# A change to a kernel

A Trainium2 kernel in raw Bass. Each change is traced through the code before it is run; then its result is given, and at the end why.

## The inputs

From the reference program:

~~~python
kernel_name = 'mk_perceiver_d2_seqx_r8_e2c65c'
~~~

The reference program's inputs, by name, type and shape:

~~~text
x: float32 [4, 128, 128]
ctx_1024: float32 [4, 2048, 128]
L0_xattn_Wq: float32 [128, 128]
L0_xattn_bq: float32 [128]
L0_xattn_Wk: float32 [128, 128]
L0_xattn_bk: float32 [128]
L0_xattn_Wv: float32 [128, 128]
L0_xattn_bv: float32 [128]
L0_xattn_Wo: float32 [128, 128]
L0_xattn_bo: float32 [128]
L0_attn_W_in: float32 [128, 512]
L0_attn_conv_w: float32 [256, 1, 4]
L0_attn_conv_b: float32 [256]
L0_attn_W_x: float32 [256, 40]
L0_attn_W_dt: float32 [8, 256]
L0_attn_b_dt: float32 [256]
L0_attn_A_log: float32 [256, 16]
L0_attn_D: float32 [256]
L0_attn_W_out: float32 [256, 128]
L0_ffn_w_gate: float32 [512, 128]
L0_ffn_w_up: float32 [512, 128]
L0_ffn_w_down: float32 [128, 512]
L1_xattn_Wg: float32 [128, 128]
L1_xattn_bg: float32 [128]
L1_xattn_Wo: float32 [128, 128]
L1_xattn_bo: float32 [128]
L1_attn_w_qkv: float32 [384, 128]
L1_attn_w_proj: float32 [128, 128]
L1_attn_b_proj: float32 [128]
L1_attn_rel_bias_table: float32 [32, 16]
L1_ffn_W1: float32 [512, 128]
L1_ffn_b1: float32 [512]
L1_ffn_W2: float32 [128, 512]
L1_ffn_b2: float32 [128]
~~~

## The kernel

This version passes the check below. Parts that the changes do not touch are left out, as marked.

~~~python
from contextlib import ExitStack
import concourse.bass as bass
from concourse import mybir
ALU = mybir.AluOpType
ACT = mybir.ActivationFunctionType
F32 = mybir.dt.float32
BF16 = mybir.dt.bfloat16
AX = mybir.AxisListType.X
P = 128
NB = 4
D = 128
T = NB * P
NH, HD = 16, 8
HG = 4
NG = NH // HG
# ... lines 16 to 18 left out
NS = 16
DTR = 8
CONV = 4
INNER = 512
IC = INNER // P
NDA = 4
# ... lines 25 to 34 left out
COLS = [("bq", 1), ("bk", 1), ("bv", 1), ("head_mask", HG), ("conv_b", DH), ("b_dt", DH), ("d_skip", DH),
        ("a_log", DH * NS), ("b1", IC), ("bg", 1), ("one_hot", BC), ("woT", D), ("head_rows", D)]
# ... lines 37 to 42 left out
def due(t, stage):
    b = (t - stage) // NG
    return b if (t - stage) % NG == 0 and 0 <= b < NB else None
STEPS = NG * (NB - 1) + TURN + 1, 4 * NB
BY_PE = tuple(range(5, NS, 2))
WEIGHTS = 9
LAST_TURN, LAST_QK = 2, 6
CHANNELS = {17: [(0, 0)], 18: [(0, 1)], 23: [(0, "gates"), (1, "gates")], 25: [(1, 0), (1, 1)]}
FILLS = {"early_in": 20, "bc_parts": 16, "hidden": 12, "hidden_rest": 12, "swiglu_out": 4}
SSM_GROUPS = [(0, 2, [(0, 0), (0, 2 * P)], (1, 0)), (2, 3, [(2, 0), (2, P)], (2, 2 * P)),
              (3, 4, [(3, 0), (5, 0)], (4, 0))]
def places(fields):
    at, out = 0, {}
# ... lines 56 to 59 left out
def two_layers(nc, early, cols, late, rows, ctx_T, taps, ctx, out):
    st = ExitStack()
    with st:
# ... lines 63 to 75 left out
        def C(name, i=0, n=1):
            return cols_sb[:, co[name][0] + i:co[name][0] + i + n]
        def L(name):
            return late_sb[:, la[name][0]:la[name][1]]
        def row(name):
            return rows_sb[:, ROWS.index(name), :]
# ... lines 82 to 87 left out
        X = [E("x").rearrange("p (b d) -> p b d", b=NB)]
        X += [sb(f"x{i}", [P, NB, D])[:, :, :] for i in range(1, 7)]
# ... lines 90 to 102 left out
        k_groups = sb("k_groups", [P, NG, T])
        v_heads = sb("v_heads", [P, NB, HG, NG, HG, HD])
        neg_max = sb("neg_max", [P, 4, HG])
        probs = sb("probs", [P, 4, HG, P])
# ... lines 107 to 128 left out
        decay = turn("ssm", [NDA, T])
        wz = turn("heads", [2, HG, NG, HG, HD], at=used["ssm"])
# ... lines 131 to 143 left out
        state = turn("ssm", [3, T], at=loop_at)
        c_sb = turn("ssm", [2, T])
        read = turn("ssm", [3, T])
        skip = turn("skip", [DH, P], at=loop_at + 12 * T)
        y2 = turn("ssm", [DH, T])
        du_T = turn("ssm", [NB, DH, P])
        du_B = turn("ssm", [NB, DH, P])
        b_tok = sb("b_tok", [P, NB, NS])
# ... lines 152 to 154 left out
        w_tmp = sb("w_tmp", [P, INNER])
        q_heads = turn("heads", [HG, T], at=8960)
        probs_T = turn("heads", [2 * NG, HG, P])
# ... lines 158 to 164 left out
        q_mul = sb("q_mul", [P, NB])
        q_gate = sb("q_gate", [P, NB])
        q_up = sb("q_up", [P, NB])
        q_rnd = turn("swiglu", [NB, D])
        xq = sb("xq", [P, NB, D], BF16)
# ... lines 170 to 175 left out
        h_mul = sb("h_mul", [P, NB])
        h_out = sb("h_out", [P, NB])
        h_rnd = turn("swiglu", [NB, INNER])
        hq = turn("swiglu", [NB, INNER], BF16)
        hq_T = turn("swiglu", [NB, IC, P], BF16)
        neg_biased = turn("self", [3, HG, P])
# ... lines 182 to 197 left out
        neg_round = sb("neg_round", [P, 1])
        rng = sb("rng", [P, 2, 2])
        zs = sb("zs", [P, 2, 8])
        t1 = turn("mlp", [T])
        t2 = turn("mlp", [T])
        h_T = turn("mlp", [IC, T])
        h_r1 = turn("mlp", [IC, T])
        h_r2 = turn("mlp", [IC, T])
        h_q = turn("mlp", [IC, T], BF16)
# ... lines 207 to 212 stand in the diff
            return n - sum(m < n for m in BY_PE)
        def late_proj(b):
            return bank[b - 2][:, 0:P]
        def sums_bank(v):
            return bank[2 if v == 2 * NB - 1 else 7]
        def turned_xn(n, b):
            at = bank[[7 - b % 2 * 4, 6 if b else 7, 5 + b % 2, 7 if b == 3 else b][n]]
            return at[:, 3 * P:4 * P] if n == 1 else at[:, b * P:b * P + P]
        def turned_xq(b):
            return bank[0 if b % 2 else 7][:, 0:P // 2].bitcast(BF16)
        def kv_bank(v, i):
            return bank[4 if v == 0 and i == 1 else 6]
        def v_tok_at(v):
            return bank[6 if v else 4][:, 2 * P:3 * P]
        names = """taps_in early_in cols_in late_in rows_in bias_out bias_in stored consts ones_set eps_set act_step dve_step
            pool_step w_red w_diag w_all w_scaled w_quant bias_vec bias_sb ln_mv ln_rstd xn xnT xnT_sb x_ready
# ... lines 229 to 235 stand in the diff
        ctx_T_in = [sem(f"s_ctx_T_in{b}") for b in range(NB)]
        ctx_T_rest_in = sem("s_ctx_T_rest_in")
        ctx_in = [sem(f"s_ctx_in{b}") for b in range(NB)]
        def done(ins, name):
            return ins.then_inc(S[name], 1)
        block = st.enter_context(nc.Block())
        @block.sync
        def _(sp_):
            sp_.dma_start(early_sb[:, :], early).then_inc(S["early_in"], 16)
            for half, here in ((slice(0, NC // 2), ctx_T_in[0]), (slice(NC // 2, NC), ctx_T_rest_in)):
# ... lines 246 to 249 left out
            sp_.dma_start(rows_sb[:, :, :].rearrange("p r d -> p (r d)"),
                          rows.partition_broadcast(P)).then_inc(S["rows_in"], 16)
# ... lines 252 to 256 left out
            sp_.wait_ge(S["state"], 2)
            skewed = bass.AP(bias_dram, 0, [[P * (REL + 2), NH], [REL + 2, P], [1, REL]])
            sp_.dma_start(skewed, bias_vec[:, None, 0:REL].to_broadcast([NH, P, REL])).then_inc(S["bias_out"], 16)
# ... lines 260 to 263 left out
            for b in (0, 2):
                sp_.wait_ge(S["x_ready"], 5 * NB + b + 1)
                sp_.dma_start(out[b], X[6][:, b, :]).then_inc(S["stored"], 16)
            sp_.wait_ge(S["stored"], 16 * NB)
        @block.gpsimd
        def _(pool):
# ... lines 270 to 276 left out
            done(pool.memset(v_heads[:, :, :, :, :, :].rearrange("p b j g k d -> p (b j g k d)"), 0.0), "pads")
            done(pool.memset(xn_pad[:, :, 0:CONV - 1], 0.0), "pads")
            done(pool.memset(decay[:, :, 0:T:P], 0.0), "pads")
            pool.wait_ge(S["early_in"], 16)
            for i, name in enumerate(("wkT", "wvT")):
                for j in range(HG):
                    done(pool.tensor_copy(wz[:, i, j, :, j, :],
                                          E(name).rearrange("p (g k d) -> p g k d", g=NG, k=HG)[:, :, j, :]), "wz")
            def add_bias(i, name):
# ... lines 286 to 290 left out
                done(pool.tensor_tensor(xb[:, :, :], X[i], row(name)[:, None, :].to_broadcast([P, NB, D]), ALU.add),
# ... lines 292 to 295 left out
            for j in range(CONV):
                done(pool.tensor_tensor(w_tap[:, j, :], L("w_in")[:, 0:DH * P], w_tap[:, j, :], ALU.mult), "w_tap")
            pool.wait_ge(S["w_scaled"], 1)
            def quantise_weight(i):
# ... lines 300 to 302 left out
                link(pool.tensor_scalar(w_tmp[:, :], L(w_names[i]), w_inv[:, i:i + 1], ROUND, ALU.mult, ALU.add))
                link(pool.tensor_scalar(w_tmp[:, :], w_tmp[:, :], ROUND + top_q, ROUND - top_q, ALU.min, ALU.max))
                done(pool.tensor_scalar(wq[i][:, :], w_tmp[:, :], -ROUND, 1.0, ALU.add, ALU.mult), "w_quant")
# ... lines 306 to 310 left out
            pool.wait_ge(S["delta_rest"], 1)
            pool.wait_ge(S["u"], DH * len(SSM_GROUPS))
            done(pool.tensor_tensor(du[:, 1, :], delta[:, 1, :], u[:, 1, :], ALU.mult), "du_rest")
            for k in range(NS * DH - 1):
                n = k // DH
                pool.wait_ge(S["state"], k + 1)
                pool.wait_ge(S["c_sb"], n + 1)
                if k >= 3:
                    pool.wait_ge(S["y"], k - 2)
                done(pool.tensor_tensor(read[:, k % 3, :], state[:, k % 3, :], c_sb[:, n % 2, :], ALU.mult), "read")
# ... lines 321 to 327 stand in the diff
            steps = [0]
            def link(ins):
                done(ins, "act_step")
                steps[0] += 1
                act.wait_ge(S["act_step"], steps[0])
            def rsqrt_var(i, b):
                act.wait_ge(S["ln_mv"], NB * i + b + 1)
                link(act.activation(lnv[:, b:b + 1], mv[:, b, 1:2], ACT.Ln, bias=eps_col[:, :]))
                done(act.activation(rstd[:, b:b + 1], lnv[:, b:b + 1], ACT.Exp, scale=-0.5), "ln_rstd")
            def copy_xn_T(n, b):
# ... lines 338 to 341 left out
                done(act.activation(dst, turned_xn(n, b), ACT.Copy), "xnT_sb")
            def keys(v):
                act.wait_ge(S["kv_ps"], 2 * v + 2 if v else 1)
                act.wait_ge(S["k_pads"], 1)
                for g in range(NG):
                    rows = slice(32 * g, 32 * g + 32)
                    ins = act.activation(k_groups[rows, g, v * P:v * P + P], bank[6][rows, 0:P], ACT.Identity,
                                         bias=C("bk")[rows, :])
                    if v == 0 and g < NG - 1:
                        done(ins, "k_first")
                done(ins, "k_sb")
            def values(v):
                act.wait_ge(S["kv_ps"], 2 * v + 2)
                done(act.activation(v_T[:, :], kv_bank(v, 1)[:, P:2 * P], ACT.Identity, bias=C("bv")), "vT_sb")
            def channel_inputs(i):
                b0, b1, conv_at, _ = SSM_GROUPS[i]
                n = (b1 - b0) * P
                for hf in range(DH):
# ... lines 360 to 362 left out
                    done(act.activation(u[:, hf, b0 * P:b1 * P], bank[at][:, col:col + n], ACT.Silu,
                                        bias=C("conv_b", hf)), "u")
            def gates(i):
                b0, b1, _, (gate_bank, at) = SSM_GROUPS[i]
                n = (b1 - b0) * P
                act.wait_ge(S["gates_ps"], i + 1)
                done(act.activation(gate[:, :, b0 * P:b1 * P],
                                    bank[gate_bank][:, at:at + DH * n].rearrange("p (h t) -> p h t", h=DH),
                                    ACT.Silu), "gate_sb")
            def heads_out(v):
                act.wait_ge(S["pv"], v + 1)
                if v >= 1:
                    act.wait_ge(S["attn"], v)
                done(act.activation(o_T[:, :], bank[5][:, 0:P], ACT.Copy), "o_sb")
            def self_keys(b):
                act.wait_ge(S["kv_ps"], 2 * NB + 1 + b // (NB - 1))
                for g in range(NG):
                    rows = slice(32 * g, 32 * g + 32)
                    ins = act.activation(k_groups[rows, g, b * P:b * P + P], bank[6][rows, b * P:b * P + P], ACT.Copy)
                done(ins, "k_sb")
            def attention(ph):
                for t in range(STEPS[ph]):
                    if ph == 0 and t % NG == 3 and t // NG + 1 < NB:
                        keys(t // NG + 1)
                    if t < 4 * NB:
                        w = ph * 16 + t
                        v, g = w // NG, t % NG
                        act.wait_ge(S["neg_max"], w + 1)
                        if w >= 4:
                            act.wait_ge(S["probs_T_ps"], w - 3)
                        if g == 0 and v >= 2:
                            act.wait_ge(S["inv_sum"], v - 1)
                        src = bank[t % 3][:, :].rearrange("p (h k) -> p h k", h=HG) if ph == 0 else neg_biased[:, t % 3]
                        for j in range(HG):
                            h = HG * g + j
# ... lines 398 to 400 left out
                        done(ins, "probs")
                    if ph == 0 and t == 1:
                        values(0)
                    if ph == 0 and t % NG == 3 and t // NG + 1 < NB:
                        values(t // NG + 1)
                    if due(t, VALUES) is not None:
                        heads_out(ph * NB + due(t, VALUES))
                    if due(t, RSTD) is not None:
                        rsqrt_var(1 if ph == 0 else 5, due(t, RSTD))
                        if ph == 0 and due(t, RSTD) == NB - 1:
                            act.preload_act_table_set("silu_and_others")
                    if ph == 0 and due(t, TURN) is not None:
                        copy_xn_T(1, due(t, TURN))
                    if ph == 1 and t in (1, 4, LAST_QK + 1):
                        self_keys((1, 4, LAST_QK + 1).index(t) + 1)
                    if ph == 1 and t == LAST_TURN:
                        copy_xn_T(3, NB - 1)
            act.preload_act_table_set("natural_log_exp_and_others")
            act.wait_ge(S["early_in"], 16)
            act.wait_ge(S["eps_set"], 1)
            rsqrt_var(0, 0)
            rsqrt_var(0, 1)
            copy_xn_T(0, 0)
            rsqrt_var(0, 2)
            copy_xn_T(0, 1)
            rsqrt_var(0, 3)
            act.wait_ge(S["cols_in"], 16)
# ... lines 428 to 430 left out
            done(act.activation(one_hot_b[:, :], C("one_hot", 0, BC), ACT.Copy), "consts")
            done(act.activation(ident_b[:, :], ident, ACT.Copy), "consts")
            done(act.activation(ident_255[:, :], ident[0:2 * IC, 0:2 * IC], ACT.Copy, scale=INV255), "consts")
            a_rates = a_neg[:, :, :].rearrange("p a n -> p (a n)")
            link(act.activation(a_rates, C("a_log", 0, DH * NS), ACT.Exp))
            done(act.activation(a_rates, a_rates, ACT.Copy, scale=-1.0), "a_neg")
# ... lines 437 to 443 left out
            for hf in range(DH):
                done(act.activation(skip[:, hf, :], ident, ACT.Copy, scale=C("d_skip", hf)), "skip")
            act.wait_ge(S["dbc_ps"], 1)
            done(act.activation(dt_low[96:96 + DTR, :], bank[6][96:96 + DTR, :], ACT.Copy), "dt_sb")
            done(act.activation(bc_parts[:, :], bank[6][0:3 * BC, :], ACT.Copy), "bc_hi")
            act.preload_act_table_set("natural_log_exp_and_others")
            for hf in range(DH):
                act.wait_ge(S["dt_ps"], hf + 1)
                done(act.activation(sp[:, hf, 0, :], bank[4 + hf][:, :], ACT.Abs, bias=C("b_dt", hf)), "sp_abs")
# ... lines 453 to 456 left out
            def copy_c(n):
                act.wait_ge(S["c_ps"], n + 1)
                if n >= 2:
                    act.wait_ge(S["read"], DH * (n - 1))
                done(act.activation(c_sb[:, n % 2, :], bank[2][:, :], ACT.Copy), "c_sb")
            def copy_du_T(hf):
                act.wait_ge(S["duT"], hf + 1)
                done(act.activation(du_T[:, :, hf, :], bank[1][:, :].rearrange("p (b c) -> p b c", b=NB), ACT.Copy),
                     "duT_sb")
            def scale_du(n):
                i = BY_PE.index(n)
                if i:
                    act.wait_ge(S["drive_pe"], DH * i)
                else:
                    act.wait_ge(S["b_tok"], 1)
                    act.wait_ge(S["duT_sb"], DH)
                for b in range(NB):
                    ins = act.activation(du_B[:, b].rearrange("p h c -> p (h c)"), du_T[:, b].rearrange("p h c -> p (h c)"),
                                         ACT.Copy, scale=b_tok[:, b, n:n + 1])
                done(ins, "du_B")
            act.wait_ge(S["a_neg"], 1)
            for k in range(NS * DH):
# ... lines 479 to 483 left out
                if k >= NDA:
                    act.wait_ge(S["state"], k - NDA + 1)
                dst = decay[:, k % NDA, :].rearrange("p (b t) -> p b t", b=NB)[:, :, 1:]
                src = delta[:, hf, :].rearrange("p (b t) -> p b t", b=NB)[:, :, 1:]
                done(act.activation(dst, src, ACT.Exp, scale=a_neg[:, hf, n:n + 1]), "decay")
                if k == 0:
                    copy_c(0)
                    act.wait_ge(S["b_tok_ps"], 1)
                    done(act.activation(b_tok[:, :, :].rearrange("p b n -> p (b n)"), bank[5][:, 0:NB * NS], ACT.Copy),
                         "b_tok")
# ... lines 494 to 500 left out
            for b in range(NB):
                act.wait_ge(S["q_mul"], b // 2 + 1)
                done(act.activation(q_rnd[:, b, :], xn[:, b, :], ACT.Identity, scale=q_mul[:, b:b + 1],
                                    bias=round_col[:, :]), "q_rnd")
            def copy_xq_T(b):
                act.wait_ge(S["xqT"], b + 1)
                done(act.activation(xq_T[:, b * P:b * P + P], turned_xq(b), ACT.Copy), "xqT_sb")
            def silu(b):
                act.wait_ge(S["q_gate"], 1)
                act.wait_ge(S["gate_ps"], b + 1)
                done(act.activation(sw[:, b, :], bank[1 + b % 2][:, :], ACT.Silu, scale=q_gate[:, b:b + 1]), "silu")
            def round_hidden(b):
                act.wait_ge(S["h_mul"], b // 2 + 1)
                done(act.activation(h_rnd[:, b, :], hid[:, b, :], ACT.Identity, scale=h_mul[:, b:b + 1],
                                    bias=round_col[:, :]), "h_rnd")
            def copy_hq_T(b):
                act.wait_ge(S["hqT"], b + 1)
                done(act.activation(hq_T[:, b].rearrange("p c t -> p (c t)"),
                                    bank[5 + b % 2][:, 0:256].bitcast(BF16), ACT.Copy), "hqT_sb")
            copy_xq_T(0)
            copy_xq_T(1)
            silu(0)
            silu(1)
            copy_xq_T(2)
            copy_xq_T(3)
            silu(2)
            silu(3)
# ... lines 528 to 536 left out
            def copy_g(b):
                act.wait_ge(S["g_ps"], b + 1)
                done(act.activation(g_T[:, b * P:b * P + P], bank[4 + b % 2][:, b * P:b * P + P], ACT.Copy),
# ... lines 540 to 552 left out
            def copy_mix(b):
# ... lines 554 to 556 left out
                done(act.activation(mix_T[:, b % 2, :], bank[6][:, (b % 2) * P:(b % 2) * P + P], ACT.Copy), "mix_sb")
            for b in range(NB):
                act.wait_ge(S["shift"], b + 1)
                for g in range(4):
                    if g == 1 and b >= 1:
                        copy_mix(b - 1)
                    if b >= 2:
                        act.wait_ge(S["p2T"], 4 * (b - 2) + g + 1)
                    done(act.activation(p2[:, b % 2, g, :], bank[g][:, :], ACT.Exp, bias=shift[:, b:b + 1],
                                        accum_out=part_sum[:, b, g:g + 1]), "p2")
                if b >= 1:
                    rsqrt_var(4, b - 1)
            copy_mix(NB - 1)
            for b in range(NB - 1):
                copy_xn_T(3, b)
            rsqrt_var(4, NB - 1)
            self_keys(0)
            attention(1)
            heads_out(2 * NB - 2)
            heads_out(2 * NB - 1)
            rsqrt_var(5, 2)
            rsqrt_var(5, 3)
            act.preload_act_table_set("gelu_and_others")
            for b in (2, 3):
                act.wait_ge(S["xn"], 5 * NB + b + 1)
                done(act.activation(X[5][:, b, :], late_proj(b), ACT.Copy), "x_ready")
            act.wait_ge(S["z_out"], 1)
            for c in range(IC):
                act.wait_ge(S["hid_ps"], c + 1)
                done(act.activation(h_T[:, c, :], bank[c][:, :], ACT.Gelu, scale=zs[:, 0, 5:6],
                                    bias=C("b1", c)), "hid_sb")
# ... lines 588 to 593 left out
            for b in (1, 3):
                act.wait_ge(S["x_ready"], 5 * NB + b + 1)
                act.dma_start(out[b], X[6][:, b, :]).then_inc(S["stored"], 16)
        @block.vector
        def _(dve):
# ... lines 599 to 609 left out
            def moments(i, b):
                if i:
                    dve.wait_ge(S["x_ready"], NB * (i - 1) + b + 1)
                link(dve.bn_stats(stats[:, b, :], X[i][:, b, :]))
                done(dve.bn_aggr(mv[:, b, :], stats[:, b, :]), "ln_mv")
            def normed(i, b):
                dve.wait_ge(S["ln_rstd"], NB * i + b + 1)
                done(dve.tensor_scalar(xn[:, b, :], X[i][:, b, :], mv[:, b, 0:1], rstd[:, b:b + 1],
                                       ALU.subtract, ALU.mult), "xn")
            def place_values(b, src):
                src = src.rearrange("p (g j d) -> p g j d", g=NG, j=HG)
                for j in range(HG):
                    ins = dve.tensor_copy(v_heads[:, b, j, :, j, :], src[:, :, j, :])
                return ins
            def keys_values(v):
                dve.wait_ge(S["v_tok_ps"], v + 1)
                done(place_values(v, v_tok_at(v)), "v_sb")
# ... lines 627 to 630 left out
            def weight_sums():
# ... lines 632 to 634 left out
                link(dve.tensor_scalar(w_scale[:, 0:3], bank[6][:, 0:3], 1.0 / (INNER * D), 1e-5, ALU.mult, ALU.max))
                done(dve.tensor_scalar(w_diag[:, :], ident[0:2, 0:2], w_pair[:, 0:1], None, ALU.mult), "w_diag")
            def weight_inverses():
                dve.wait_ge(S["w_all"], 1)
                link(dve.tensor_scalar(w_scale[:, 3:5], bank[6][:, 8:10], INV127, 1e-8, ALU.mult, ALU.max))
                done(dve.reciprocal(w_inv[:, :], w_scale[:, :]), "w_scaled")
            def queries(ph, b):
                dve.wait_ge(S["q_ps"], (2 if b else 1) if ph == 0 else 3 + b // (NB - 1))
                dve.wait_ge(S["cols_in"], 16)
                cols = slice(b * P, b * P + P)
                for j in range(HG):
                    if ph == 0:
                        ins = dve.tensor_scalar(q_heads[:, j, cols], bank[5][:, cols], C("bq"), C("head_mask", j),
                                                ALU.add, ALU.mult)
                    else:
# ... lines 650 to 655 stand in the diff
                    dve.wait_ge(S["pv"], w // NG - 1)
                done(dve.tensor_copy(probs_T[:, w % (2 * NG)].rearrange("p h k -> p (h k)"),
                                     bank[3 + w % 2][:, :]), "probs_T_sb")
            def scaled(v):
                dve.wait_ge(S["o_sb"], v + 1)
                dve.wait_ge(S["spread_ps"], v + 1)
                if v >= 2:
                    dve.wait_ge(S["proj"], v - 1)
                done(dve.tensor_tensor(attn_T[:, v % 2, :], o_T[:, :], sums_bank(v)[:, P:2 * P], ALU.mult), "attn")
            def inverse(v):
# ... lines 666 to 678 left out
            def attention(ph):
                i_out = 1 if ph == 0 else 5
                for t in range(STEPS[ph]):
                    if t < 4 * NB:
                        w = ph * 16 + t
                        b, g = t // NG, t % NG
# ... lines 685 to 688 left out
                        src = bank[t % 3][:, :].rearrange("p (h k) -> p h k", h=HG)
                        if ph == 0:
                            if w >= 4:
                                dve.wait_ge(S["probs"], w - 3)
                            done(dve.tensor_reduce(neg_max[:, w % 4, :], src, AX, ALU.max, negate=True), "neg_max")
                        else:
                            dve.wait_ge(S["bias_in"], 16)
                            dve.wait_ge(S["probs"], w - 2)
                            for j in range(HG):
                                ins = dve.tensor_tensor_reduce(neg_biased[:, t % 3, j, :], src[:, j, :],
# ... lines 699 to 712 stand in the diff
                        scaled(ph * NB + due(t, SCALE))
                    if due(t, ADD) is not None:
                        b = due(t, ADD)
                        v = ph * NB + b
                        dve.wait_ge(S["proj"], v + 1)
                        dve.wait_ge(S["xb_ready"], 1 if ph == 0 else 3)
                        done(dve.tensor_tensor(X[i_out][:, b, :], bank[5][:, 2 * P:3 * P], xb[:, b, :], ALU.add),
                             "x_ready")
                        moments(i_out, b)
# ... lines 722 to 729 left out
                    if ph == 0 and t % NG == 0 and 0 < t // NG < NB:
                        keys_values(t // NG)
# ... lines 732 to 748 left out
            def affine_bounds(i, w):
                z = zs[:, i, :]
                at = mark(dve.tensor_scalar(z[:, 7:8], rng[:, i, 1:2], z[:, 1:2], 255.0, ALU.mult, ALU.mult))
                done(dve.tensor_tensor(z[:, 5:6], z[:, 0:1], w_scale[:, w:w + 1], ALU.mult), "z_out")
                after(at)
                link(dve.tensor_scalar(z[:, 2:3], z[:, 7:8], ROUND, ROUND, ALU.add, ALU.max))
                link(dve.tensor_scalar(z[:, 6:7], z[:, 2:3], ROUND + 255.0, -1.0, ALU.min, ALU.mult))
# ... lines 756 to 760 left out
            done(dve.memset(k_groups[:, :, :].rearrange("p g k -> p (g k)"), 0.0), "k_pads")
# ... lines 762 to 768 left out
            queries(0, 0)
# ... lines 770 to 777 left out
            for hf in range(DH):
                dve.wait_ge(S["sp_abs"], hf + 1)
                ins = dve.tensor_scalar(du[:, hf, :], bank[4 + hf][:, :], C("b_dt", hf), 0.0, ALU.add, ALU.max)
# ... lines 781 to 786 left out
            done(dve.tensor_tensor(du[:, 0, :], delta[:, 0, :], u[:, 0, :], ALU.mult), "du")
            def drive(k):
                n, hf = k // DH, k % DH
                dve.wait_ge(S["b_ps"], spreads_before(n) + 1)
                if k >= 3:
                    dve.wait_ge(S["state"], k - 2)
                if k == 2:
                    dve.wait_ge(S["b_tok"], 1)
                done(dve.tensor_tensor(bank[3 + k % 3][:, :], du[:, hf, :], bank[spread_bank(n)][:, :], ALU.mult), "drive")
            dve.wait_ge(S["du"], 1)
            drive(0)
            for k in range(NS * DH):
                if k == 1:
                    drive(2)
                    dve.wait_ge(S["du_rest"], 1)
                    drive(1)
                if k >= 2 and k + 1 < NS * DH and (k + 1) // DH not in BY_PE:
                    drive(k + 1)
                if k // DH in BY_PE:
                    dve.wait_ge(S["drive_pe"], DH * BY_PE.index(k // DH) + k % DH + 1)
                else:
                    dve.wait_ge(S["drive"], 3 if k == 1 else drives_before(k) + 1)
                dve.wait_ge(S["decay"], k + 1)
                if k >= 3:
                    dve.wait_ge(S["read"], k - 2)
                done(dve.tensor_tensor_scan(state[:, k % 3, :], decay[:, k % NDA, :], bank[3 + k % 3][:, :], 0.0,
                                            ALU.mult, ALU.add), "state")
            last = NS * DH - 1
            dve.wait_ge(S["state"], last + 1)
            dve.wait_ge(S["c_sb"], NS)
            dve.wait_ge(S["y"], last - 2)
            done(dve.tensor_tensor(read[:, last % 3, :], state[:, last % 3, :], c_sb[:, (NS - 1) % 2, :], ALU.mult),
                 "read_last")
            dve.wait_ge(S["gate_sb"], len(SSM_GROUPS))
            for hf in range(DH):
                dve.wait_ge(S["y"], DH * (NS - 1) + hf + 1)
                done(dve.tensor_tensor(y2[:, hf, :], bank[6 + hf][:, :], gate[:, hf, :], ALU.mult), "y2")
            for b in range(NB):
                dve.wait_ge(S["out_ps"], b + 1)
                done(dve.tensor_tensor(X[2][:, b, :], bank[b][:, 0:P], X[1][:, b, :], ALU.add), "x_ready")
                moments(2, b)
            def token_steps(src, size, step, inv, mul, pair, ready, between=()):
                cols = slice(2 * pair, 2 * pair + 2)
# ... lines 830 to 842 left out
                done(dve.tensor_scalar(mul[:, cols], inv[:, cols], 127.0, None, ALU.mult), ready)
# ... lines 844 to 846 left out
            token_steps(xn, q_abs, q_step, q_inv, q_mul, 0, "q_mul",
                        [lambda: normed(2, 2), lambda: normed(2, 3)])
            dve.wait_ge(S["xn"], 3 * NB)
            token_steps(xn, q_abs, q_step, q_inv, q_mul, 1, "q_mul")
            dve.wait_ge(S["w_scaled"], 1)
            done(dve.tensor_scalar(q_gate[:, :], q_step[:, :], w_scale[:, 0:1], INV127, ALU.mult, ALU.mult), "q_gate")
            link(dve.tensor_scalar(q_up[:, :], q_step[:, :], w_scale[:, 1:2], INV127, ALU.mult, ALU.mult))
            for b in range(NB):
                dve.wait_ge(S["q_rnd"], b + 1)
                done(dve.tensor_scalar(xq[:, b, :], q_rnd[:, b, :], -ROUND, None, ALU.add), "xq")
            def hidden(b):
                dve.wait_ge(S["silu"], b + 1)
                dve.wait_ge(S["up_ps"], b + 1)
                done(dve.scalar_tensor_tensor(hid[:, b, :], bank[3 + b % 2][:, :], q_up[:, b:b + 1], sw[:, b, :],
                                              ALU.mult, ALU.mult), "hid")
            def rounded(b):
                dve.wait_ge(S["h_rnd"], b + 1)
                done(dve.tensor_scalar(hq[:, b, :], h_rnd[:, b, :], -ROUND, None, ALU.add), "hq")
# ... lines 865 to 867 left out
            token_steps(hid, h_abs, h_step, h_inv, h_mul, 0, "h_mul", [lambda: hidden(2)])
            hidden(3)
            dve.wait_ge(S["hid"], NB)
            token_steps(hid, h_abs, h_step, h_inv, h_mul, 1, "h_mul", [lambda: rounded(0), lambda: rounded(1)])
            link(dve.tensor_scalar(h_out[:, :], h_step[:, :], w_scale[:, 2:3], INV127, ALU.mult, ALU.mult))
            rounded(2)
            rounded(3)
            for b in range(NB):
                dve.wait_ge(S["down"], b + 1)
                done(dve.scalar_tensor_tensor(X[3][:, b, :], bank[7 if b % 2 else 0][:, 0:D], h_out[:, b:b + 1],
                                              X[2][:, b, :], ALU.mult, ALU.add), "x_ready")
# ... lines 879 to 890 left out
            def finish_gated(b):
# ... lines 892 to 896 left out
                done(dve.scalar_tensor_tensor(X[4][:, b, :], bank[7][:, 128 + (b % 2) * P:256 + (b % 2) * P],
                                              inv[:, b:b + 1], xb[:, b, :], ALU.mult, ALU.add), "x_ready")
# ... lines 899 to 910 left out
                    done(dve.tensor_copy(p2_T[:, w % 4].rearrange("p c q -> p (c q)"), bank[4 + w % 2][:, :]), "p2T_sb")
                    if b + 1 < NB:
                        maximum(b + 1, g)
                    if g == 2 and b >= 1:
                        finish_gated(b - 1)
                        moments(4, b - 1)
                if b + 1 < NB:
                    shifts(b + 1)
                if b >= 1:
                    normed(4, b - 1)
# ... lines 921 to 926 stand in the diff
                dve.wait_ge(S["proj"], NB + b + 1)
                link(dve.bn_stats(stats[:, b, :], late_proj(b)))
                done(dve.bn_aggr(mv[:, b, :], stats[:, b, :]), "ln_mv")
            def late_normed(b):
                dve.wait_ge(S["ln_rstd"], 5 * NB + b + 1)
                done(dve.tensor_scalar(xn[:, b, :], late_proj(b), mv[:, b, 0:1], rstd[:, b:b + 1],
                                       ALU.subtract, ALU.mult), "xn")
            turned_probs(8 * NB - 2)
            inverse(2 * NB - 1)
# ... lines 936 to 950 left out
            rounded_at = mark(dve.tensor_scalar(t1, bank[6][:, :], zs[:, 0, 1:2], ROUND, ALU.mult, ALU.add))
# ... lines 952 to 963 left out
            rounded_at = mark(dve.tensor_scalar(h_r1[:, last, :], h_T[:, last, :], zs[:, 1, 1:2], ROUND,
                                                ALU.mult, ALU.add))
# ... lines 966 to 984 left out
            for b in range(NB):
                dve.wait_ge(S["down8"], b + 1)
                done(dve.scalar_tensor_tensor(X[6][:, b, :], bank[3 + b][:, 0:D], zs[:, 1, 5:6], xb[:, b, :],
                                              ALU.mult, ALU.add), "x_ready")
        @block.tensor
        def _(pe):
            def mm(dst, lhsT, rhs, start=True, stop=True):
                return pe.matmul(dst, lhsT, rhs, start=start, stop=stop)
            def turn_xn(i, n, b):
# ... lines 994 to 1004 left out
                if n == 0 and b == 0:
                    pe.wait_ge(S["wz"], HG)
# ... lines 1007 to 1010 left out
            def keys_values(v, i):
                if v >= 2:
                    pe.wait_ge(S["v_sb"], v)
                elif v == 1:
                    pe.wait_ge(S["k_sb"], 1)
                for j in range(HG):
                    pe.wait_ge(ctx_T_rest_in if v == 0 and j >= HG // 2 else ctx_T_in[v], 16)
                    for g in range(NG):
                        ins = mm(kv_bank(v, i)[32 * g:32 * g + 32, i * P:i * P + P],
                                 wz[:, i, j, g].rearrange("p k d -> p (k d)"),
                                 ctx_T_sb[:, v, NG * j + g, :], j == 0, j == HG - 1)
                done(ins, "kv_ps")
            def turn_values(v):
                pe.wait_ge(S["k_sb"], v + 1)
                pe.wait_ge(S["vT_sb"], v + 1)
                done(pe.transpose(v_tok_at(v), v_T[:, :], ident), "v_tok_ps")
            def weight_sums():
                pe.wait_ge(S["v_sb"], NB)
# ... lines 1029 to 1037 left out
            def channels(i, part):
                b0, b1, conv_at, (gate_bank, at) = SSM_GROUPS[i]
                n = (b1 - b0) * P
                pe.wait_ge(S["xnT_sb"], NB + b1)
                if part == "gates":
                    for hf in range(DH):
                        ins = mm(bank[gate_bank][:, at + hf * n:at + hf * n + n],
                                 L("w_in")[:, (DH + hf) * P:(DH + hf + 1) * P], xn_pad[:, b0:b1, CONV - 1:])
                    done(ins, "gates_ps")
                    return
                pe.wait_ge(S["w_tap"], CONV)
                conv_bank, col = conv_at[part]
                for j in range(CONV):
                    ins = mm(bank[conv_bank][:, col:col + n], w_tap[:, j, part * P:part * P + P],
                             xn_pad[:, b0:b1, j:j + P], j == 0, j == CONV - 1)
                done(ins, "conv_ps")
            def self_queries_keys(b0, b1):
# ... lines 1055 to 1061 stand in the diff
            def self_values():
                pe.wait_ge(S["xnT_sb"], 4 * NB)
                for b in range(NB):
                    ins = mm(bank[7][:, b * P:b * P + P], xn_T[:, b * P:b * P + P], L("wqkvT")[:, 2 * D:3 * D])
                done(ins, "v_ps")
            def turn_probs(w):
                pe.wait_ge(S["probs"], w + 1)
                if w >= 2:
                    pe.wait_ge(S["probs_T_sb"], w - 1)
                if w == 1:
                    pe.wait_ge(S["v_sb"], 1)
                for j in range(HG):
                    ins = pe.transpose(bank[3 + w % 2][:, j * P:j * P + P], probs[:, w % 4, j, :], ident)
                done(ins, "probs_T_ps")
            def turn_inverse(ph, b):
# ... lines 1077 to 1082 left out
                elif ph == 1:
                    pe.wait_ge(S["v_sb"], 2 * NB)
# ... lines 1085 to 1087 left out
            def heads(ph, b):
                v = ph * NB + b
                pe.wait_ge(S["probs_T_sb"], 4 * v + 4)
                pe.wait_ge(S["v_sb"], v + 1)
                pe.wait_ge(S["q_heads"], (ph + 1) * NB)
# ... lines 1093 to 1096 left out
                for j in range(HG):
                    for g in range(NG):
                        ins = mm(bank[5][32 * g:32 * g + 32, 0:P],
                                 v_heads[:, b, j, g].rearrange("p k d -> p (k d)"),
                                 probs_T[:, (4 * v + g) % (2 * NG), j, :], j == 0, j == HG - 1)
                done(ins, "pv")
            def spread_inverse(ph, b):
                v = ph * NB + b
                pe.wait_ge(S["invT_sb"], v + 1)
                done(mm(sums_bank(v)[:, P:2 * P], C("head_rows", 0, D)[0:NH, :], inv_T[:, :]), "spread_ps")
            def attention(ph):
                w_o = C("woT", 0, D) if ph == 0 else L("w_projT")
                for t in range(STEPS[ph]):
                    if t < 4 * NB:
                        b, g = t // NG, t % NG
                        if ph == 0 and t < NG - 1:
                            pe.wait_ge(S["k_first"], t + 1)
                        else:
                            pe.wait_ge(S["k_sb"], ph * NB + b + 1)
                        pe.wait_ge(S["q_heads"], ph * NB + b + 1)
                        if t >= 3:
                            pe.wait_ge(S["probs" if ph == 0 else "neg_max"], ph * 16 + t - 2)
                        for j in range(HG):
                            ins = mm(bank[t % 3][:, j * P:j * P + P],
                                     q_heads[:, j, b * P:b * P + P], k_groups[:, g, b * P:b * P + P])
                        done(ins, "scores")
                    if ph == 0 and t == 0:
                        turn_xn(0, 0, 2)
                        turn_xn(0, 0, 3)
                        pe.wait_ge(S["wz"], 2 * HG)
                        keys_values(0, 1)
                    if ph == 0 and t == 1:
                        pe.wait_ge(S["xnT_sb"], NB)
                        done(mm(bank[5][:, P:T], E("wqT"), xn_T[:, P:T]), "q_ps")
                    if ph == 0 and t % NG in (1, 2) and t // NG + 1 < NB:
                        keys_values(t // NG + 1, t % NG - 1)
# ... lines 1133 to 1136 left out
                    if ph == 0 and t % NG == 0 and 0 < t // NG < NB:
                        turn_values(t // NG)
# ... lines 1139 to 1148 left out
                    if ph == 1 and t == LAST_TURN:
                        turn_xn(4, 3, NB - 1)
                    if ph == 1 and t == LAST_QK:
                        self_queries_keys(NB - 1, NB)
                    if ph == 1 and t == LAST_TURN + 1:
# ... lines 1154 to 1165 left out
            pe.wait_ge(S["wz"], HG)
# ... lines 1167 to 1169 left out
            done(mm(bank[5][:, 0:P], E("wqT"), xn_T[:, 0:P]), "q_ps")
# ... lines 1171 to 1174 left out
            for i, (b0, b1, _, _) in enumerate(SSM_GROUPS):
                cols = slice(b0 * P, b1 * P)
# ... lines 1177 to 1187 left out
            def spread_b(n):
                if n == 2:
                    pe.wait_ge(S["drive"], DH + 1)
                elif n > 2:
                    pe.wait_ge(S["drive"], drives_before(DH * n))
                else:
                    pe.wait_ge(S["gate_sb"], len(SSM_GROUPS))
                if n not in BY_PE:
                    done(mm(bank[spread_bank(n)][:, :], one_hot_b[0:3 * BC, n:n + 1].to_broadcast([3 * BC, P]),
                            bc_parts[:, :]), "b_ps")
            def spread_c(n):
                if n >= 1:
                    pe.wait_ge(S["c_sb"], n)
                done(mm(bank[2][:, :], one_hot_b[0:3 * BC, NS + n:NS + n + 1].to_broadcast([3 * BC, P]),
                        bc_parts[:, :]), "c_ps")
            def tokens_of_b():
# ... lines 1204 to 1208 left out
                done(ins, "b_tok_ps")
            def turn_du(hf):
                if hf:
                    pe.wait_ge(S["duT_sb"], hf)
                else:
                    pe.wait_ge(S["drive"], 2 * DH)
                for b in range(NB):
                    ins = pe.transpose(bank[1][:, b * P:b * P + P], du[:, hf, b * P:b * P + P], ident)
                done(ins, "duT")
            def drive(k):
                n, hf = k // DH, k % DH
                pe.wait_ge(S["du_B"], BY_PE.index(n) + 1)
                pe.wait_ge(S["state"], k - 2)
                for b in range(NB):
                    ins = pe.transpose(bank[3 + k % 3][:, b * P:b * P + P], du_B[:, b, hf, :], ident)
                done(ins, "drive_pe")
# ... lines 1225 to 1232 left out
            for k in range(NS * DH):
# ... lines 1234 to 1242 left out
                if (k + 3) // DH in BY_PE:
                    drive(k + 3)
                if k == NS * DH - 1:
                    pe.wait_ge(S["read_last"], 1)
                else:
                    pe.wait_ge(S["read"], k + 1)
                done(mm(bank[6 + hf][:, :], ident, read[:, k % 3, :], False, n == NS - 1), "y")
            for hf in range(DH):
                pe.wait_ge(S["y2"], hf + 1)
                for b in range(NB):
                    ins = mm(bank[b][:, 0:P], y2[:, hf, b * P:b * P + P],
                             L("w_out")[:, hf * D:hf * D + D], hf == 0, hf == DH - 1)
                    if hf == DH - 1:
                        done(ins, "out_ps")
            def turn_xq(b):
                pe.wait_ge(S["xq"], b + 1)
                if b >= 2:
                    pe.wait_ge(S["xqT_sb"], b - 1)
                done(pe.transpose(turned_xq(b), xq[:, b, :], ident_b[:, :]), "xqT")
            def gate_up(b):
                pe.wait_ge(S["w_quant"], 2)
                pe.wait_ge(S["xqT_sb"], b + 1)
                if b >= 2:
                    pe.wait_ge(S["silu"], b - 1)
                done(mm(bank[1 + b % 2][:, :], xq_T[:, b * P:b * P + P], wq[0][:, :]), "gate_ps")
                if b >= 2:
                    pe.wait_ge(S["hid"], b - 1)
                done(mm(bank[3 + b % 2][:, :], xq_T[:, b * P:b * P + P], wq[1][:, :]), "up_ps")
# ... lines 1271 to 1316 left out
            def mix(b, g):
# ... lines 1318 to 1322 left out
                for c in range(4):
                    ins = mm(bank[6][:, (b % 2) * P:(b % 2) * P + P], ctx_sb[:, b, HG * c + g, :], p2_T[:, w % 4, c, :],
# ... lines 1325 to 1343 left out
            for b in range(NB):
                ins = mm(bank[7][:, b:b + 1], xn_T[:, b * P:b * P + P], C("bg"))
# ... lines 1346 to 1383 left out
            def extremes(i):
# ... lines 1385 to 1388 left out
                done(mm(bank[7][:, 256:256 + 2 * IC], ext_row[:, i:i + 1].to_broadcast([2 * IC, P]), ident_255[:, :]),
# ... lines 1390 to 1431 left out
def packed(inputs):
    import numpy as np
    a = {k: np.asarray(v) for k, v in inputs.items()}
    def rows_of(m, at=0):
# ... lines 1436 to 1442 left out
    head_mask = np.zeros((P, HG), np.float32)
    one_hot = np.zeros((P, BC), np.float32)
    for p in range(P):
        head_mask[p, p // HD % HG] = HD ** -0.5
# ... lines 1447 to 1455 left out
    cols = {"bq": col(a["L0_xattn_bq"]), "bk": col(a["L0_xattn_bk"]), "bv": col(a["L0_xattn_bv"]), "head_mask": head_mask,
            "conv_b": col(a["L0_attn_conv_b"]),
            "b_dt": col(a["L0_attn_b_dt"]), "d_skip": col(a["L0_attn_D"]), "a_log": by_chunk(a["L0_attn_A_log"]),
            "b1": col(a["L1_ffn_b1"]), "bg": col(a["L1_xattn_bg"]), "one_hot": one_hot,
# ... lines 1460 to 1465 left out
    rows = [a[n] for n in ("L0_xattn_bo", "L1_xattn_bo", "L1_attn_b_proj", "L1_ffn_b2")]
    context = a["ctx_1024"]
    return {
# ... lines 1469 to 1471 left out
        "rows": np.ascontiguousarray(np.concatenate(rows)),
        "ctx_T": np.ascontiguousarray(context.reshape(NB, P, NG, HG, D).transpose(0, 4, 3, 2, 1).reshape(NB, D, NC, P)),
# ... lines 1474 to 1486 left out
~~~

## The check

Each version is built for the chip and then run in the instruction-level simulator with its race detector on. The run must end, and the outputs must be finite and agree with the reference within bounds. A version can fail by a data race, a semaphore race, a deadlock, NaN or inf, wrong values, a read of memory that it has not written, or a refusal by the build. The simulator fills memory that was never written with NaN and refuses most reads of bytes that still belong to an earlier tile.

## Change 1, to the kernel above

~~~diff
--- before.py
+++ after.py
@@ -207,6 +207,8 @@
         bank = [st.enter_context(nc.psum_tensor(f"bank{i}", [P, 512], F32)) for i in range(8)]
         def spread_bank(n):
             return 1 if n == 1 else 0
+        q_raw = X[2]
+        v_raw = w_tmp[:, :].rearrange("p (b d) -> p b d", b=NB)
         def drives_before(k):
             return k - DH * sum(n < k // DH for n in BY_PE)
         def spreads_before(n):
@@ -229,7 +231,7 @@
             xb_ready q_ps q_heads wz kv_ps k_first k_sb vT_sb v_tok_ps v_ps v_sb scores neg_max probs probs_T_ps
             probs_T_sb pv inv_sum invT_ps invT_sb spread_ps o_sb attn proj gates_ps conv_ps w_tap u gate_sb dbc_ps
             bc_hi bc_parts dt_sb dt_ps sp_abs sp_exp dt_base delta delta_rest du du_rest read_last skip a_neg pads k_pads b_ps c_ps c_sb
-            decay drive drive_pe b_tok_ps b_tok duT duT_sb du_B state read y y2 out_ps q_mul q_rnd h_mul h_rnd xq q_gate xqT xqT_sb gate_ps up_ps silu
+            decay drive drive_pe b_tok_ps b_tok duT duT_sb du_B state read y y2 out_ps q_raw v_raw q_mul q_rnd h_mul h_rnd xq q_gate xqT xqT_sb gate_ps up_ps silu
             hid hq hqT hqT_sb down g_ps g_sb g_scores c_gate_ps c_gate row_max shift p2 p2T p2T_sb mix mix_sb
             fin ext ext_ps ext_row rng z_inv z_out xnT_all xq8 hid_ps hid_sb h_round h_clip h_q h_q_last down8""".split()
         S = {n: sem("s_" + n) for n in names}
@@ -321,7 +323,22 @@
             for i in (3, 4):
                 quantise_weight(i)
             add_bias(3, "bo1")
+            def scatter_queries(b, copied):
+                pool.wait_ge(S["q_raw"], copied)
+                for j in range(HG):
+                    ins = pool.tensor_tensor(q_heads[:, j, b * P:b * P + P], q_raw[:, b, :],
+                                             C("head_mask", j).to_broadcast([P, P]), ALU.mult)
+                done(ins, "q_heads")
+            scatter_queries(1, 1)
             add_bias(4, "b_proj")
+            scatter_queries(2, 1)
+            pool.wait_ge(S["v_raw"], 1)
+            for b in range(NB):
+                for j in range(HG):
+                    ins = pool.tensor_copy(v_heads[:, b, j, :, j, :],
+                                           v_raw[:, b, :].rearrange("p (g j d) -> p g j d", g=NG, j=HG)[:, :, j, :])
+                done(ins, "v_sb")
+            scatter_queries(3, 2)
             add_bias(5, "b2")
         @block.scalar
         def _(act):
@@ -650,6 +667,9 @@
                         ins = dve.tensor_scalar(q_heads[:, j, cols], bank[5][:, cols], C("head_mask", j), None,
                                                 ALU.mult)
                 done(ins, "q_heads")
+            def copy_queries(b0, b1):
+                dve.wait_ge(S["q_ps"], 3 + b0 // (NB - 1))
+                done(dve.tensor_copy(q_raw[:, b0:b1, :].rearrange("p b d -> p (b d)"), bank[5][:, b0 * P:b1 * P]), "q_raw")
             def turned_probs(w):
                 dve.wait_ge(S["probs_T_ps"], w + 1)
                 if w // NG >= 2:
@@ -699,14 +719,13 @@
                                                                rel_bias[:, HG * g + j, :], -1.0, HIGHEST,
                                                                ALU.add, ALU.min, neg_max[:, w % 4, j:j + 1])
                             done(ins, "neg_max")
-                    query_steps = (2, 3, 4) if ph == 0 else (1, 3, LAST_QK + 1)
-                    if t in query_steps:
-                        queries(ph, query_steps.index(t) + 1)
-                    if ph == 1 and t in (LAST_TURN + 2, LAST_TURN + 3):
+                    if ph == 0 and t in (2, 3, 4):
+                        queries(0, t - 1)
+                    if ph == 1 and t == LAST_QK + 1:
+                        copy_queries(NB - 1, NB)
+                    if ph == 1 and t == LAST_TURN + 2:
                         dve.wait_ge(S["v_ps"], 1)
-                        for b in range(2):
-                            b += 2 * (t - LAST_TURN - 2)
-                            done(place_values(b, bank[7][:, b * P:b * P + P]), "v_sb")
+                        done(dve.tensor_copy(v_raw.rearrange("p b d -> p (b d)"), bank[7][:, :]), "v_raw")
                     if 0 <= t - LAG < 4 * NB:
                         turned_probs(ph * 16 + t - LAG)
                     if due(t, SCALE) is not None:
@@ -921,6 +940,7 @@
             finish_gated(NB - 1)
             moments(4, NB - 1)
             queries(1, 0)
+            copy_queries(1, NB - 1)
             normed(4, NB - 1)
             attention(1)
             def late_moments(b):
@@ -1055,7 +1075,7 @@
                 cols = slice(b0 * P, b1 * P)
                 pe.wait_ge(S["xnT_sb"], 3 * NB + b1)
                 if b0:
-                    pe.wait_ge(S["q_heads"], NB + b0)
+                    pe.wait_ge(S["q_raw"], 1)
                     pe.wait_ge(S["k_sb"], NB + b0)
                 done(mm(bank[5][:, cols], L("wqkvT")[:, 0:D], xn_T[:, cols]), "q_ps")
                 done(mm(bank[6][:, cols], L("wqkvT")[:, D:2 * D], xn_T[:, cols]), "kv_ps")
~~~

### Trace

1. Hunks in order.
 - Names: `q_raw = X[2]` ([P, NB, D] fp32) and `v_raw` = `w_tmp` viewed as [P, 4, 128].
 - Semaphores: `q_raw` and `v_raw` are added.
 - Pool: `scatter_queries` writes `q_heads`; new copies write `v_heads`. They are interleaved with `add_bias(4)` and `add_bias(5)`.
 - Vector: `copy_queries` copies bank 5 to `q_raw`. In phase 1, the `queries` calls inside `attention` and `place_values` go; a copy of bank 7 to `v_raw` at t = 4 and `copy_queries(3, 4)` at t = 7 replace them. `copy_queries(1, 3)` follows `queries(1, 0)`.
 - Tensor: `self_queries_keys` with b0 > 0 waits `q_raw` >= 1 in place of `q_heads` >= NB + b0.

2. Operand legality. Pool may not touch PSUM, as the Trainium skill's PSUM page states. `scatter_queries` reads `q_raw[:, b, :]` (SBUF) and `C("head_mask", j)` (SBUF, [P,1] broadcast to [P,P]) and writes `q_heads` (SBUF). The value copies read `w_tmp` and write `v_heads`, both SBUF. Vector reads one PSUM tensor per copy and writes fp32 SBUF. Shapes: `v_heads[:, b, j, :, j, :]` is [P, NG, HD]; the source with index j fixed is [P, 4, 8]. They agree. All operands start at partition 0, so no quadrants differ.

3. Who writes `head_mask` before Pool reads it? The cols DMA signals `cols_in`. Pool has no printed wait on it here, but it waits `q_raw` >= 1, and Vector passed `dve.wait_ge(S["cols_in"], 16)` in `queries` before that increment. The chain is transitive, so the read is ordered.

4. `X[2]` as scratch: is the old content still needed? Printed readers are `moments(2, b)`, `normed(2, b)` and the `X[3]` computation, all Vector and all before `queries(1, 0)`. `add_bias` is called with 3, 4, 5 in the printed lines; phase 0's bias is for X[0] or is left out. Layer 1 reads X[3] and later. The overwrite by Vector follows its own earlier reads, and `moments(4, NB - 1)` before it waits `x_ready` >= 4 * NB, which Vector raises after those reads, so the reuse holds.

5. `w_tmp` as `v_raw`: could Pool still be quantising? Pool's last uses are in `quantise_weight(4)`, before `add_bias(3, "bo1")`. `finish_gated(b)` reads `xb[:, b, :]`, which `add_bias(3)` produces; its own wait is among left-out lines 892 to 896. Vector reaches t = 4 of `attention(1)` only after `finish_gated(3)`.
 A second, printed path exists: scores at t = 4 need `q_heads` >= NB + 1 + 1 = 6. The sixth increment is Pool's `scatter_queries(1, 1)`, which Pool issues after `quantise_weight(4)` and `add_bias(3)`. Vector at t = 4 consumes those scores before the `v_raw` copy. Pool's cores each run in order, and an instruction completes when all eight are done, so that increment covers the `w_tmp` reads. The write is ordered without leaning on the hidden line.

6. Counts on `q_ps`. Phase 0 gives 1 and 2; `self_queries_keys(0, 3)` gives 3; `(3, 4)` gives 4. `copy_queries(1, 3)` waits 3 + 1//3 = 3 and reads bank 5 columns 128 to 383. `copy_queries(3, 4)` waits 3 + 1 = 4 and reads 384 to 511. Both match.

7. Bank 5 conflict: can Tensor write it while Vector reads? The t = 6 write waits `q_raw` >= 1, which the first copy raises after `queries(1, 0)` on the same FIFO. Next writer is `heads(1, b)`, behind `q_heads` >= 8; the eighth comes from `scatter_queries(3, 2)`, behind `q_raw` >= 2, hence after the second copy. No overlap.

8. Bank 7: `self_values` writes four blocks and signals `v_ps`; Vector copies the whole bank and signals `v_raw`. Later phase 1 users sit behind `v_sb` >= 2 * NB = 8 in `turn_inverse`, or behind the waits in `heads`. Pool raises 5 to 8 only after `v_raw` >= 1. The bank is free by then.

9. Can different increments meet one wait? `q_heads`: Vector raises 1 to 5, Pool 6, 7, 8. Pool's first follows `q_raw` 1, whose copy follows `queries(1, 0)`. So `>= 5` can only mean block 0, and 6 to 8 come in block order 1, 2, 3. `v_sb`: Vector 1 to 4 in phase 0, Pool 5 to 8 after `v_raw`. `q_raw` 1 and 2 are both Vector, in order. Each Pool increment sits on the last of four copies; per-core order makes it cover the other three.

10. Does scattering blocks 1 and 2 earlier, before t = 1, trample arena bytes at `at=8960`? Both follow the first copy, which follows `finish_gated(3)` and `queries(1, 0)` on Vector. `queries(1, 0)` already writes block 0 columns for all four j across the same 8 KiB at that point. The gated buffers have been consumed for all four blocks once the last mix result is read. Phase 0 score reads are long past. Arena offsets of some buffers are left out; the printed order gives no live overlap.
 `v_heads` is its own buffer and was last read by phase 0 `heads`, well before.

11. Deadlock question, Pool's serial order.
 - `scatter(1)` needs `q_raw` 1: raised before `attention(1)`.
 - `add_bias(4)` needs X[4], complete before `queries(1, 0)`.
 - `scatter(2)` needs nothing new, so t = 8 scores get 7.
 - The value copies need `v_raw` at Vector t = 4. That needs `v_ps`; the call under `t == LAST_TURN + 1` is left out, though the guard is t = 3. Scores at t = 4 need only count 6.
 - `scatter(3)` needs `q_raw` 2 at Vector t = 7, which needs `q_ps` 4 from Tensor t = 6, which needs `q_raw` 1 and `k_sb` >= 7, given by `self_keys(2)` at Scalar t = 4.
 - Scores at t = 12 need count 8. `heads` already waited for 8, formerly also produced at Vector t = 7.
 Every edge points backward in step number, so no cycle appears. `add_bias(4)` also still gives `xb_ready` 3 before the adds that want it.

12. Values: the copies are unscaled, and Pool multiplies by `head_mask` exactly as the removed Vector form did, with no bias in phase 1. `queries(0, t - 1)` gives blocks 1, 2, 3 at t = 2, 3, 4, as before. The arithmetic is unchanged.

13. Weighing: no fault was found. The riskiest new access is Vector's write of `v_raw` over `w_tmp`, closed by `pe.wait_ge(S["q_heads"], ph * NB + b + 1)` at t = 4 behind Pool's scatter. Remaining doubt lies in left-out arena offsets and waits. The forecast is a pass.

Verdict before the run: it passes the check (chance of passing: 87 in 100).

### Result

The version passed the check.

## Why change 1 passed

A near version failed with a data race:

~~~text
RaceCondition: Serialization hazard (Pool instruction with Q7 core 2 reading SBUF partitions 32-47 then Pool instruction with Q7 core 0 reading SBUF partitions 32-47): the earlier instruction is Pool instruction #76 and engine Pool is only synchronized with Pool instructions through #72 when the current instruction issues; two Q7 cores both reading, or both writing, the same 16 SBUF partitions at the same time can corrupt data and hang the Pool engine (seen on trn2 hardware). Make the Pool engine wait for the earlier instruction's completion before it issues the current one.
Earlier instruction:
[cut]
~~~

From that version to this one (the hunks that bear on the fault; 5 others are left out):

~~~diff
--- before.py
+++ after.py
@@ -330,12 +330,7 @@
                                              C("head_mask", j).to_broadcast([P, P]), ALU.mult)
                 done(ins, "q_heads")
-                pool.wait_ge(S["k_raw"], copied)
-                for g in range(NG):
-                    rows = slice(32 * g, 32 * g + 32)
-                    ins = pool.tensor_copy(k_groups[rows, g, b * P:b * P + P], k_raw[rows, b, :])
-                done(ins, "k_sb")
-            scatter_queries_keys(1, 1)
+            scatter_queries(1, 1)
             add_bias(4, "b_proj")
-            scatter_queries_keys(2, 1)
+            scatter_queries(2, 1)
             pool.wait_ge(S["v_raw"], 1)
             for b in range(NB):
@@ -397,14 +392,10 @@
                     act.wait_ge(S["attn"], v)
                 done(act.activation(o_T[:, :], bank[5][:, 0:P], ACT.Copy), "o_sb")
-            def self_keys():
-                act.wait_ge(S["kv_ps"], 2 * NB + 1)
+            def self_keys(b):
+                act.wait_ge(S["kv_ps"], 2 * NB + 1 + b // (NB - 1))
                 for g in range(NG):
                     rows = slice(32 * g, 32 * g + 32)
-                    ins = act.activation(k_groups[rows, g, 0:P], bank[6][rows, 0:P], ACT.Copy)
+                    ins = act.activation(k_groups[rows, g, b * P:b * P + P], bank[6][rows, b * P:b * P + P], ACT.Copy)
                 done(ins, "k_sb")
-            def copy_keys(b0, b1):
-                act.wait_ge(S["kv_ps"], 2 * NB + 1 + b0 // (NB - 1))
-                done(act.activation(k_raw[:, b0:b1, :].rearrange("p b d -> p (b d)"), bank[6][:, b0 * P:b1 * P], ACT.Copy),
-                     "k_raw")
             def attention(ph):
                 for t in range(STEPS[ph]):
@@ -438,6 +429,6 @@
                     if ph == 0 and due(t, TURN) is not None:
                         copy_xn_T(1, due(t, TURN))
-                    if ph == 1 and t == LAST_QK + 1:
-                        copy_keys(NB - 1, NB)
+                    if ph == 1 and t in (1, 4, LAST_QK + 1):
+                        self_keys((1, 4, LAST_QK + 1).index(t) + 1)
                     if ph == 1 and t == LAST_TURN:
                         copy_xn_T(3, NB - 1)
@@ -597,6 +588,5 @@
                 copy_xn_T(3, b)
             rsqrt_var(4, NB - 1)
-            self_keys()
-            copy_keys(1, NB - 1)
+            self_keys(0)
             attention(1)
             heads_out(2 * NB - 2)
~~~

The easiest break was Pool instructions following each other with no wait between them. The Trainium skill says such instructions are no barrier between Q7 cores. The message states the deciding rule: two cores must not both read, or both write, the same 16 partitions at once. Cores count from the operand's start partition.

Every Pool operand added here starts at partition 0, as in `pool.tensor_tensor(q_heads[:, j, b * P:b * P + P], q_raw[:, b, :],` and `pool.tensor_copy(v_heads[:, b, j, :, j, :],`. Each group of 16 partitions therefore keeps one core, whose own order suffices for this hazard.

The near version also ran `pool.tensor_copy(k_groups[rows, g, b * P:b * P + P], k_raw[rows, b, :])` with `rows = slice(32 * g, 32 * g + 32)`. At g = 1 core 0 reads partitions 32-47; a full-height instruction gives them to core 2. The pair is likely the last head-mask multiply (#76) and that g = 1 copy. `pool.wait_ge(S["k_raw"], copied)` waits on Scalar's increment, not on Pool's own completion, and the message puts Pool's synchronisation at #72. Different tensors do not help, because the rule concerns partitions.

Here `self_keys(b)` makes the sliced copies on Scalar.

On a chip. No chip run of this version is shown, and a pass in the simulator leaves that open.

The trace in hindsight. Step 2 decided it: "All operands start at partition 0" is the fact that matters, though it was used for Vector's quadrant rule. Steps 5 and 9 then used per-core order without asking whether a partition could change core. 

The recounts hold: scores at t = 4 need 4 + 1 + 1 = 6, the `k_sb` wait is 4 + 3 = 7, and `heads` needs 8. Steps 6, 8, 10 and 11 rest partly on left-out lines: the self query and value calls, bank users, arena offsets and the gated-attention tail. The pass settles those doubts for the simulator's run only.

To carry over. When work moves to Pool, compare the start partitions of Pool instructions: a slice starting at 32 beside a full-height operand, both read or both written, gives the same 16 partitions to two cores, and needs a wait on Pool's own completion or an explicit drain.
